# A change to a kernel

A Trainium2 kernel in raw Bass. Each change is traced through the code before it is run; then its result is given, and at the end why.

## The inputs

From the reference program:

~~~python
kernel_name = 'mk_hybrid_d1_jaxref_r8_9868c2'
~~~

The reference program's inputs, by name, type and shape:

~~~text
L0_attn_a_x: float32 [2, 1024, 128]
L0_attn_a_W_query: float32 [128, 128]
L0_attn_a_W_key: float32 [128, 128]
L0_attn_a_W_value: float32 [128, 128]
L0_attn_a_W_proj: float32 [128, 128]
L0_attn_a_b_proj: float32 [128]
L0_attn_b_in_proj_w: float32 [384, 128]
L0_attn_b_in_proj_b: float32 [384]
L0_attn_b_out_w: float32 [128, 128]
L0_attn_b_out_b: float32 [128]
L0_ffn_Wr: float32 [8, 128]
L0_ffn_br: float32 [8]
L0_ffn_Wl1: float32 [8, 128, 512]
L0_ffn_bl1: float32 [8, 512]
L0_ffn_Wl2: float32 [8, 256, 128]
L0_ffn_bl2: float32 [8, 128]
L0_ffn_biases_N: float32 [8]
~~~

## The kernel

This version passes the check below. Parts that the changes do not touch are left out, as marked.

~~~python
from contextlib import ExitStack
import concourse.bass as bass
from concourse import mybir
F32 = mybir.dt.float32
BF16 = mybir.dt.bfloat16
F32R = mybir.dt.float32r
ALU = mybir.AluOpType
ACT = mybir.ActivationFunctionType
AX = mybir.AxisListType
P = 128
BATCH, TOKENS, DIM = 2, 1024, 128
ROLL = 32
TILES = TOKENS // P
QUADS = BATCH * 2
QT = 4
QCOLS = QT * P
EPS = 1e-5
A_HEADS, A_DIM = 16, 8
GROUP = 4
GROUPS = A_HEADS // GROUP
UNITS = BATCH * GROUPS
PARTS = 3
PAIR_ROWS = PARTS * PARTS * A_DIM
MAX_ROWS_FROM = PAIR_ROWS + PARTS
SCORE_ROWS = MAX_ROWS_FROM + PARTS
VCOLS = A_DIM + 1
A_SCALE = float(A_DIM) ** -0.5
EXPERTS, HID = 8, 256
B_HEADS, B_DIM, WIN = 8, 16, 64
B_PAIRS = B_HEADS // 2
WINS_PER_QUAD = QCOLS // WIN
B_SCALE = float(B_DIM) ** -0.5
NEG_BIG = -1e30
NEG_HUGE = -3e38
STEPS = []
for _c in range(2):
    for _j in range(4 * _c + 4):
        _q = max(P * _j, QCOLS * _c)
        STEPS.append((_c, _j, _q, QCOLS * (_c + 1) - _q))
N_STEPS = len(STEPS)
DIAG = [s for s, (c, j, q, w) in enumerate(STEPS) if q == P * j]
LAST_STEP = [3, N_STEPS - 1]
ROUNDS = []
for _i in range(TILES):
    for _h in range(GROUP):
        for _kc in range(1 + (_i >= QT)):
            ROUNDS.append((_i, _h, _kc, min(QCOLS, P * (_i + 1) - QCOLS * _kc)))
N_ROUNDS = len(ROUNDS)
HALF_ROUNDS = QT * GROUP
RING = 3
AHEAD = 3
def stage_plan():
    plan = [("S1", r) for r in range(AHEAD)] + [("CTX_PREV", 1), ("MAX", 1)]
    work = sum(w for _, _, _, w in ROUNDS) / sum(GROUP * w for _, _, _, w in STEPS)
    r, done1, done2 = AHEAD, sum(ROUNDS[r][3] for r in range(AHEAD)), 0
    maxed = False
    def rounds_until(goal):
        nonlocal r, done1
        while r < N_ROUNDS and done1 < goal:
            plan.append(("S1", r))
            done1 += ROUNDS[r][3]
            r += 1
    for s in range(N_STEPS):
        for half in range(2):
            plan.append(("S2", 2 * s + half))
            done2 += 2 * STEPS[s][3]
            if half and s >= 1:
                plan.append(("PV", s - 1))
                if s - 1 == LAST_STEP[0]:
                    plan.append(("CTX_COPY", 0))
                if s - 1 == LAST_STEP[0] + 1:
                    plan.append(("CTX", 0))
            rounds_until(done2 * work)
        if not maxed and r >= HALF_ROUNDS + RING and s >= 7:
            plan.append(("MAX_NEXT", 0))
            maxed = True
    rounds_until(1 << 30)
    plan += [("PV", N_STEPS - 1), ("CTX_COPY", 1)]
    return plan
PLAN = stage_plan()
EARLY = {2: "NORM", 6: "TURN", 8: "ROUTER", 12: "ROUTER_EXP", 19: "WEIGHTS"}
ITEMS = [(n, f) for n in range(EXPERTS) for f in range(2)]
TURN_AT = 4
X_LOW_AT = 5
ROUTE_AT = 6
ROUTE_EXP_AT = 8
WEIGHTS_AT = 14
DOWN_LAG = 3
FINISH_AT = (1, 3, 5, 7)
Y_TURN_AT = DOWN_LAG + 1
Y_ADD_AT = Y_TURN_AT + 1
K_ACT, K_DVE, K_POOL = range(0, 4), range(4, 6), range(6, 8)
FIRST_QK_AT, FIRST_K_AT, FIRST_V_AT = 8, 9, 14
def b_plan():
    plan = []
    pairs = QUADS * QT
    for t in range(pairs + 5):
        c, j = t // QT + 1, t % QT
        if t < pairs:
            plan.append(("S", t))
        for kind, lag in (("T", 2), ("O", 4), ("W", 3), ("Y", 5)):
            if 0 <= t - lag < pairs:
                plan.append((kind, t - lag))
        if t < pairs:
            plan.append(("E", t))
        if t >= 5 and (t - 5) % QT == QT - 1:
            plan.append(("ADD", (t - 5) // QT))
        if c < QUADS:
            plan += [[("STEPS", 2 * QUADS + c)], [("NORM", 2 * QUADS + c)], [("QK", c), ("K_MASK", 2 * c)],
                     [("K_MASK", 2 * c + 1), ("V", c)]][j]
        plan += {13: [("STEPS", 3 * QUADS)], 14: [("NORM", 3 * QUADS)], 15: [("ROUTER", 0)],
                 17: [("ROUTER_EXP", 0)], 20: [("WEIGHTS", 0)]}.get(t, [])
    return plan
B_PLAN = b_plan()
class Chain:
    def __init__(self, eng, sem):
        self.eng, self.sem, self.n = eng, sem, 0
    def add(self, ins):
        self.n += 1
        return ins.then_inc(self.sem, 1)
    def settle(self):
        if self.n:
            self.eng.wait_ge(self.sem, self.n)
def build(nc, x, w_q, w_k, w_v, w_proj, b_proj, b_in_wt, b_in_b, b_in_b_t, b_out_wt, b_out_b,
          wr_t, br, wl1, bl1_t, wl2, bl2, biases, ident, ident_bf, causal, key_rows,
          expert_rows, head_mask, order, out):
    with ExitStack() as ctx:
        def sb(name, shape, dt=F32):
            return ctx.enter_context(nc.sbuf_tensor(name, shape, dt))
        def sem(name):
            return ctx.enter_context(nc.semaphore(name))
        q_dram = nc.dram_tensor("q_parts", [BATCH, 2, A_HEADS, 2 * PARTS - 1, A_DIM, QCOLS], BF16).ap()
        k_dram = nc.dram_tensor("k_parts", [BATCH, A_HEADS, PARTS, A_DIM, TOKENS], BF16).ap()
        xs = sb("x_rolled", [P, BATCH * TILES, DIM])
        xn = sb("x_normed", [P, QT, DIM])
        xn_t = sb("x_normed_t", [P, BATCH, TOKENS + ROLL])
        ident_s = sb("ident_s", [P, P])
        ident_b = sb("ident_b", [P, P], BF16)
        causal_s = sb("causal_s", [P, P], BF16)
        wa = sb("attn_a_weights", [P, 4, DIM])
        bproj_s = sb("bproj_s", [P, DIM])
        stats = sb("stats", [P, QT, 6])
        mv = sb("mean_var", [P, QT, 2])
        var_eps = sb("var_eps", [P, QT])
        minus_half = sb("minus_half", [P, QT])
        rstd = sb("rstd", [P, QT])
        v_s = sb("v_ones", [P, BATCH * TILES, A_HEADS, VCOLS])
        neg_max = sb("neg_max", [P, 2, GROUP, TILES])
        max_joined = sb("max_joined", [P, GROUP, QT])
        max_rest = sb("max_rest", [P, GROUP, QT])
        max_parts = sb("max_parts", [P, PARTS, GROUP, QT], BF16)
        max_t = sb("max_t", [PARTS * GROUP * QT, P], BF16)
        ctx_s = sb("ctx_s", [P, QCOLS])
        ctx_rec = sb("ctx_rec", [P, QT, GROUP])
# ... lines 155 to 164 left out
        with ExitStack() as early:
            region = early.enter_context(nc.sbuf_tensor("stacked_q_k", [P, BATCH, A_HEADS * TOKENS], F32))
            probs = early.enter_context(nc.sbuf_tensor("probs", [P, 2, GROUP, QCOLS], F32))
            scratch = early.enter_context(nc.sbuf_tensor("scratch", [P, 8, QCOLS], F32))
# ... lines 169 to 177 left out
        before = nc.sbuf_bytes_remaining
# ... lines 179 to 215 left out
        ps = ctx.enter_context(nc.psum_tensor("ps", [P, 8, QCOLS], F32))
        MISC = 7
# ... lines 218 to 283 left out
        s_y_t = sem("y_transposed")
        s_added = sem("y_added")
        s_bqk = sem("b_qk_done")
        s_bq_c = sem("b_q_copied")
# ... lines 288 to 304 left out
        def rolled(dram, b):
            full = TILES - 1
            yield (xs[:, b * TILES:b * TILES + full, :],
                   dram[b, ROLL:ROLL + full * P, :].rearrange("(t p) d -> p t d", p=P))
            yield xs[0:P - ROLL, b * TILES + full, :], dram[b, ROLL + full * P:TOKENS, :]
            yield xs[P - ROLL:P, b * TILES + full, :], dram[b, 0:ROLL, :]
        def quad_cols(c):
            return c // 2, ROLL + (c % 2) * QCOLS
        def b_banks(c):
            return (MISC, 6) if c == 0 else (0, 1)
        def norm_bank(g):
            return 0 if g in (QUADS, 3 * QUADS) else MISC
# ... lines 317 to 340 left out
        def norm_dve(dve, chain, g):
            for _ in norm_steps(dve, chain, g):
                pass
        def norm_pool(pool, g):
            pool.wait_ge(s_var, g + 1)
            if g:
                pool.wait_ge(s_normed, QT * g)
            nc.gpsimd.tensor_tensor(rstd[:], var_eps[:], minus_half[:], ALU.pow).then_inc(s_std, 1)
        def norm_pe(pe, g, bank=MISC):
            pe.wait_ge(s_normed, QT * (g + 1))
            for t in range(QT):
                ins = nc.tensor.transpose(ps[:, bank, t * P:(t + 1) * P], xn[:, t, :], ident_s[:])
            ins.then_inc(s_norm_t, 1)
        def norm_copy(act, g, r=None, bank=MISC):
            b, col = quad_cols(g % QUADS)
            act.wait_ge(s_norm_t, g + 1)
            if r is not None:
                if r >= 2:
                    act.wait_ge(s_up, 2 * len(ITEMS) * (r - 1))
                nc.scalar.copy(xh[:, r % 2, :], ps[:, bank, :]).then_inc(s_xh, 1)
            nc.scalar.copy(xn_t[:, b, col:col + QCOLS], ps[:, bank, :]).then_inc(s_xt, 1)
            if g < QUADS and g % 2:
                nc.scalar.copy(xn_t[:, b, 0:ROLL], ps[:, MISC, QCOLS - ROLL:QCOLS]).then_inc(s_xt, 1)
        PARTS_OUT = 2 * 16 * (3 * PARTS - 1)
        def xt_count(g):
            return g + 1 + (2 if g >= 3 else 1 if g >= 1 else 0)
# ... lines 367 to 383 left out
        def load_w2(sp):
            sp.wait_ge(s_wlo, 4)
            for f in range(2):
                sp.dma_start(scratch[:, 0:4, :].rearrange("p a (n f d) -> p (a n) f d", n=2, f=2)[:, :, f, :],
                             wl2[:, f * P:(f + 1) * P, :].rearrange("n h d -> h n d")).then_inc(s_w2, 16)
        W_PIECES = EXPERTS + EXPERTS // 2
        def w_piece(m):
            if m < EXPERTS:
                return scratch[:, m, :], w1_hi[:, m, :], w1_lo[:, m, :]
            e = slice(2 * (m - EXPERTS), 2 * (m - EXPERTS) + 2)
            raw = scratch[:, m - EXPERTS, :].rearrange("p (n f d) -> p n f d", n=2, f=2)
            return raw, w2_hi[:, e], w2_lo[:, e]
        def w_piece_at(u, sh):
            s, half = divmod(sh, 2)
            plain = [t for t in range(N_STEPS) if t not in DIAG]
            if u > GROUPS and half and s in plain:
                m = (u - GROUPS - 1) * len(plain) + plain.index(s)
                return m if m < W_PIECES else None
            return None
        @block.sync
        def _(sp):
# ... lines 405 to 438 left out
            for n in range(2 * UNITS):
# ... lines 440 to 446 left out
                sp.dma_start(q_rows[b][MAX_ROWS_FROM:SCORE_ROWS, half, hg * GROUP:(hg + 1) * GROUP, :]
                             .rearrange("r h (t q) -> r (h t) q", q=P), max_t[:]).then_inc(s_maxd, 16)
            sp.wait_ge(s_added, 3 * QUADS)
            for b in range(BATCH):
                for src, dst in rolled(out, b):
                    sp.dma_start(dst, src).then_inc(s_out, 16)
            sp.wait_ge(s_out, 96)
        W_ALL = 16 * 13
        @block.gpsimd
        def _(pool):
# ... lines 457 to 488 left out
            def mask_of(u, s):
                d = len(DIAG) * u + DIAG.index(s)
                pool.wait_ge(s_probs, GROUP * (N_STEPS * u + s + 1))
                tile = probs[:, s % 2, :, 0:P]
                nc.gpsimd.affine_select(out=tile, in_=tile, compare_op=ALU.is_ge, fill=0.0, base=0,
                                        pattern=[[0, GROUP], [1, P]], channel_multiplier=-1).then_inc(s_masked, 1)
            max_parts_of(0, 0)
            for u in range(UNITS):
                for kind, n in PLAN:
                    if kind == "S2" and n % 2 and n // 2 in DIAG:
                        mask_of(u, n // 2)
                    if kind == "S2" and u == UNITS - 1 and EARLY.get(n) == "NORM":
                        norm_pool(pool, QUADS)
                    if kind == "S2" and w_piece_at(u, n) is not None:
# ... lines 503 to 510 left out
            def b_k_mask(c, heads):
                pool.wait_ge(s_bk1, c + 1)
                if c >= 2:
                    pool.wait_ge(s_bs, QT * (c - 1))
                for h in heads:
                    nc.gpsimd.tensor_scalar(bk_s[:, c % 2, h, :], bk1_s, mask_s[:, h:h + 1], None, ALU.mult)\
                        .then_inc(s_bkp, 1)
            def expert_items(f_index, items):
                for i in items:
                    if f_index == QUADS - 1 and i - FIRST_K_AT - 2 in (0, 2):
                        b_k_mask(0, [K_POOL[(i - FIRST_K_AT - 2) // 2]])
                    k = len(ITEMS) * f_index + i
                    pool.wait_ge(s_gate, k + 1)
                    pool.wait_ge(s_wide_c, k // 2 + 1)
                    if k >= 2:
                        pool.wait_ge(s_lo, k - 1)
                    nc.gpsimd.tensor_tensor(hidden[:, k % 2, :], gated[:, k % 2, :], ew_wide[:, (k // 2) % 2, :],
                                            ALU.mult).then_inc(s_hid, 1)
# ... lines 529 to 536 left out
            def moe(g0, r0):
                for c in range(QUADS):
                    expert_items(r0 + c, (0, 1))
                    if c + 1 < QUADS or g0 == QUADS:
                        norm_pool(pool, g0 + c + 1)
                    expert_items(r0 + c, range(2, len(ITEMS)))
            moe(QUADS, 0)
            for kind, n in B_PLAN:
                if kind == "STEPS":
                    norm_pool(pool, n)
                if kind == "K_MASK" and n % 2 == 0:
                    b_k_mask(n // 2, K_POOL)
            moe(3 * QUADS, QUADS)
        @block.scalar
        def _(act):
            def parts_act(n):
                act.wait_ge(s_qk_psum, n + 1)
                if n >= 4:
                    act.wait_ge(s_parts_out, PARTS_OUT)
                p = part_s[:, n % 2, n // 2 % 2]
                nc.scalar.copy(p[:, 0, :], ps[:, n % 2, :]).then_inc(s_part1, 1)
            def parts_act2(n):
                act.wait_ge(s_rest, n + 1)
                nc.scalar.copy(part_s[:, n % 2, n // 2 % 2, 1, :], rest_s[:, n % 2, :]).then_inc(s_part2, 1)
            def v_act(c):
                act.wait_ge(s_v_psum, c + 1)
                nc.scalar.copy(v_s[:, c * QT:(c + 1) * QT, :, 0:A_DIM],
                               ps[:, 2 + c % 2, :].rearrange("p (t h d) -> p t h d", t=QT, h=A_HEADS)).then_inc(s_v, 1)
# ... lines 565 to 573 left out
            def max_copy(u, half):
                n = 2 * u + half
                act.wait_ge(s_maxt, n + 1)
                if n:
                    act.wait_ge(s_maxd, 16 * n)
                nc.scalar.copy(max_t[:], max_bank(ps)).then_inc(s_maxc, 1)
            def exps(u, sh):
                s, half = divmod(sh, 2)
                c, j, q, w = STEPS[s]
                k = N_STEPS * u + s
                if k >= 2 and half == 0:
                    act.wait_ge(s_pv, k - 1)
                for h in (2 * half, 2 * half + 1):
                    n = GROUP * k + h
                    act.wait_ge(s_s2, n + 1)
                    nc.scalar.activation(probs[:, s % 2, h, 0:w], ps[:, RING + n % RING, 0:w], ACT.Exp,
                                         scale=A_SCALE).then_inc(s_probs, 1)
            def ctx_copy(u, half):
                n = 2 * u + half
                act.wait_ge(s_pv, N_STEPS * u + LAST_STEP[half] + 1)
                if n:
                    act.wait_ge(s_ctx_t, n)
                nc.scalar.copy(ctx_s[:], ps[:, 6, :]).then_inc(s_ctx_copied, 1)
            def ctx_finish(b, halves=(0, 1)):
                for k in halves:
                    act.wait_ge(s_ctxf_t, 2 * b + k + 1)
                    if b and k == 0:
                        act.wait_ge(s_proj, 2)
                    bank = k if b == 0 else 6
                    nc.scalar.copy(ctx_t[:, k * QCOLS:(k + 1) * QCOLS], ps[:, bank, :]).then_inc(s_ctxf, 1)
                    if k == 0:
                        nc.scalar.copy(ctx_t[:, TOKENS:TOKENS + ROLL], ps[:, bank, 0:ROLL]).then_inc(s_ctxf, 1)
            def router_exp(g, r):
                act.wait_ge(s_rshift, r + 1)
                nc.scalar.activation(r_s[5], r_s[4], ACT.Exp).then_inc(s_rexp, 1)
            def ew_copy(r, banks=(MISC, MISC - 1)):
                act.wait_ge(s_ew_t, r + 1)
                nc.scalar.copy(ew_rows[0:PARTS * EXPERTS, r % 2, :], ew_bank(ps, banks[0])).then_inc(s_ew_c, 1)
                nc.scalar.copy(ew_t[0:EXPERTS, r % 2, :], ps[0:EXPERTS, banks[1], :]).then_inc(s_ew_c, 1)
            max_copy(0, 0)
            for u in range(UNITS):
                for kind, n in PLAN:
                    if kind == "S2":
                        exps(u, n)
                        m = w_piece_at(u, n)
                        if m is not None:
# ... lines 620 to 624 left out
                            nc.scalar.copy(hi, raw).then_inc(s_whi, 1)
                        early = EARLY.get(n) if u == UNITS - 1 else None
                        if early == "TURN":
                            norm_copy(act, QUADS, 0, 0)
                        if early == "ROUTER_EXP":
                            router_exp(QUADS, 0)
                        if early == "WEIGHTS":
                            ew_copy(0, (0, 1))
                    if kind == "MAX":
# ... lines 634 to 640 left out
            def b_q_copy(c):
                act.wait_ge(s_bqk, 2 * c + 1)
                if c >= 2:
                    act.wait_ge(s_bs, QT * (c - 1))
                nc.scalar.activation(bq_s[:, c % 2, :], ps[:, b_banks(c)[0], :], ACT.Identity, bias=b_bin[:, 0:1])\
                    .then_inc(s_bq_c, 1)
            def b_k_copy(c):
                act.wait_ge(s_bqk, 2 * c + 2)
                if c:
                    act.wait_ge(s_bkp, len(K_POOL) * c)
                    act.wait_ge(s_bkd, len(K_DVE) * c)
                nc.scalar.activation(bk1_s, ps[:, b_banks(c)[1], :], ACT.Identity, bias=b_bin[:, 1:2]).then_inc(s_bk1, 1)
            def b_k_mask(c, heads):
                for h in heads:
                    nc.scalar.activation(bk_s[:, c % 2, h, :], ps[:, b_banks(c)[1], :], ACT.Identity,
                                         bias=mask_bias[:, h:h + 1], scale=mask_s[:, h:h + 1]).then_inc(s_bk_c, 1)
            def high(k):
                act.wait_ge(s_hid, k + 1)
                if k >= 3:
                    act.wait_ge(s_down, k - 2)
                nc.scalar.copy(hid_hi[:, k % 3, :], hidden[:, k % 2, :]).then_inc(s_hi, 1)
            def expert_items(f, pieces):
                for i, (n, half) in enumerate(ITEMS):
# ... lines 664 to 675 left out
                    nc.scalar.activation(silu_s[:, k % 2, :], ps[:, 2 * (k % 2), :], ACT.Silu,
                                         bias=bl1_s[:, n, half:half + 1]).then_inc(s_silu, 1)
                    if i or f % QUADS:
                        high(k - 1)
                    if i in pieces:
                        pieces[i]()
            def y_copy(f):
                act.wait_ge(s_down, len(ITEMS) * (f + 1))
                if f:
                    act.wait_ge(s_y_t, f)
                nc.scalar.copy(y_s, ps[:, 5, :]).then_inc(s_y_c, 1)
            def moe(g0, r0):
                for c in range(QUADS):
                    pieces = {}
                    if c + 1 < QUADS:
                        pieces = {TURN_AT: lambda c=c: norm_copy(act, g0 + c + 1, r0 + c + 1),
                                  ROUTE_EXP_AT: lambda c=c: router_exp(g0 + c + 1, r0 + c + 1),
                                  WEIGHTS_AT: lambda c=c: ew_copy(r0 + c + 1)}
                    elif g0 == QUADS:
                        pieces = {TURN_AT: lambda: norm_copy(act, 2 * QUADS), FIRST_QK_AT: lambda: b_q_copy(0),
                                  FIRST_K_AT: lambda: b_k_copy(0)}
                        for h in K_ACT:
                            pieces[FIRST_K_AT + 1 + h] = lambda h=h: b_k_mask(0, [h])
                    if r0 + c == 0:
                        pieces[FINISH_AT[0]] = lambda: ctx_finish(1, (0,))
                        pieces[FINISH_AT[1]] = lambda: ctx_finish(1, (1,))
                    expert_items(r0 + c, pieces)
                high(len(ITEMS) * (r0 + QUADS) - 1)
                y_copy(r0 + QUADS - 1)
            act.wait_ge(s_late, 1)
            moe(QUADS, 0)
            def b_exp(p):
                act.wait_ge(s_bshift, p + 1)
                nc.scalar.activation(b_p[:, p % 3], b_p[:, p % 3], ACT.Exp, scale=B_SCALE).then_inc(s_bexp, 1)
            def b_pt_copy(p):
                act.wait_ge(s_bpt, p + 1)
                if p >= 2:
                    act.wait_ge(s_bo, p - 1)
                nc.scalar.copy(b_pt[:, p % 2], ps[:, 4, :].rearrange("p (g q) -> p g q", g=B_PAIRS)).then_inc(s_bpt_c, 1)
            def b_ot_copy(p):
                act.wait_ge(s_bot, p + 1)
                if p >= 2:
                    act.wait_ge(s_by, p - 1)
                nc.scalar.copy(b_ot[:, p % 2, :], ps[:, MISC, 0:P]).then_inc(s_bot_c, 1)
            for kind, n in B_PLAN:
                if kind == "NORM":
                    norm_copy(act, n, QUADS if n == 3 * QUADS else None, norm_bank(n))
                if kind == "QK":
                    b_q_copy(n)
                    b_k_copy(n)
                if kind == "K_MASK":
                    b_k_mask(n // 2, K_ACT[2 * (n % 2):2 * (n % 2) + 2])
                if kind == "E":
# ... lines 729 to 731 left out
                if kind == "O":
                    b_ot_copy(n)
                if kind == "ROUTER_EXP":
                    router_exp(3 * QUADS, QUADS)
                if kind == "WEIGHTS":
                    ew_copy(QUADS, (0, 1))
            moe(3 * QUADS, QUADS)
        @block.vector
        def _(dve):
# ... lines 741 to 751 left out
            def row_max(u, r):
                i, h, kc, w = ROUNDS[r]
                n = N_ROUNDS * u + r
                dve.wait_ge(s_s1, n + 1)
                if u and r == 0:
                    dve.wait_ge(s_maxp, 2 * u)
                nc.vector.tensor_reduce(neg_max[:, kc, h, i:i + 1], ps[:, n % RING, 0:w], AX.X, ALU.max,
                                        negate=True).then_inc(s_s1_read, 1)
                if r == N_ROUNDS - 1:
                    dve.wait_ge(s_s1_read, n + 1)
                    nc.vector.tensor_tensor(max_joined[:], neg_max[:, 0, :, QT:TILES], neg_max[:, 1, :, QT:TILES],
                                            ALU.min).then_inc(s_joined, 1)
# ... lines 764 to 779 left out
            def project(b, halves=(0, 1)):
                for k in halves:
                    c = 2 * b + k
                    dve.wait_ge(s_proj, c + 1)
                    x4 = xs[:, c * QT:(c + 1) * QT, :]
                    chain.settle()
                    nc.vector.tensor_tensor(x4, ps[:, k + 1 if b == 0 else 6, :].rearrange("p (t d) -> p t d", t=QT), x4, ALU.add)\
                        .then_inc(s_proj_read, 1)
                    dve.wait_ge(s_proj_read, c + 1)
                    chain.add(nc.vector.tensor_tensor(x4, x4, bproj_s[:].unsqueeze(1).to_broadcast([P, QT, DIM]), ALU.add))
            def x_low_steps(g, r):
                b, col = quad_cols(g % QUADS)
                dve.wait_ge(s_xt, xt_count(g))
                dve.wait_ge(s_xh, r + 1)
                if r >= 2:
                    dve.wait_ge(s_up, 2 * len(ITEMS) * (r - 1))
                nc.vector.tensor_tensor(xl[:, r % 2, :], xn_t[:, b, col:col + QCOLS], xh[:, r % 2, :].bitcast(F32),
                                        ALU.subtract).then_inc(s_xl, 1)
                yield
# ... lines 799 to 890 left out
            def route(g, r, bank=MISC):
                for _ in route_steps(g, r, bank):
                    pass
            for r in range(N_ROUNDS):
                row_max(0, r)
            for u in range(UNITS):
                for kind, n in PLAN:
# ... lines 898 to 901 left out
                    if kind == "CTX_PREV" and u % GROUPS:
                        ctx_norm(u - 1, 1)
                    early = EARLY.get(n) if kind == "S2" and u == UNITS - 1 else None
                    if early == "NORM":
                        norm_dve(dve, chain, QUADS)
                    if early == "ROUTER":
                        dve.wait_ge(s_w, W_ALL)
                        for _ in x_low_steps(QUADS, 0):
# ... lines 910 to 915 left out
            def low(k):
                dve.wait_ge(s_hi, k + 1)
                if k >= 3:
                    dve.wait_ge(s_down, k - 2)
                nc.vector.tensor_tensor(hid_lo[:, k % 3, :], hidden[:, k % 2, :], hid_hi[:, k % 3, :].bitcast(F32),
                                        ALU.subtract).then_inc(s_lo, 1)
            def b_v(c):
                for k in range(2):
                    dve.wait_ge(s_bv, 2 * c + k + 1)
                    if c >= 2:
                        dve.wait_ge(s_bo, QT * (c - 1))
                    for e in range(2):
                        lanes = slice(WIN * e, WIN * (e + 1))
                        src = ps[lanes, b_banks(c)[k], :].rearrange("p (w g e d) -> p w g e d", w=4, g=B_PAIRS, e=2)[:, :, :, e, :]
                        bias = b_bv[lanes, :].rearrange("p (g e d) -> p g e d", g=B_PAIRS, e=2)[:, :, e, :]
                        for w in range(4):
                            nc.vector.tensor_tensor(b_vbd[lanes, c % 2, 4 * k + w, :, e * B_DIM:(e + 1) * B_DIM],
                                                    src[:, w], bias, ALU.add).then_inc(s_bv_c, 1)
            def b_k_mask(c, heads):
                dve.wait_ge(s_bk1, c + 1)
                if c >= 2:
                    dve.wait_ge(s_bs, QT * (c - 1))
                for h in heads:
                    nc.vector.tensor_scalar(bk_s[:, c % 2, h, :], bk1_s, mask_s[:, h:h + 1], None, ALU.mult)\
                        .then_inc(s_bkd, 1)
            def expert_items(f, between):
                def take(i):
                    for steps, first, count in between:
                        if i >= first:
                            for _ in range(count):
                                if next(steps, "end") == "end":
                                    break
                for i, (n, half) in enumerate(ITEMS):
# ... lines 949 to 953 left out
                    nc.vector.scalar_tensor_tensor(out=gated[:, k % 2, :], in0=ps[:, 2 * (k % 2) + 1, :],
                                                   scalar=bl1_s[:, n, 2 + half:3 + half], in1=silu_s[:, k % 2, :],
                                                   op0=ALU.add, op1=ALU.mult).then_inc(s_gate, 1)
                    take(i)
                    if i or f % QUADS:
                        low(k - 1)
                        take(i)
                    if i == Y_ADD_AT and f % QUADS:
                        y_add(f - 1)
                    if f == 0 and i in FINISH_AT[2:]:
                        project(1, (FINISH_AT.index(i) - 2,))
                    if f == QUADS - 1 and i - FIRST_K_AT - 1 in range(len(K_DVE)):
                        b_k_mask(0, [K_DVE[i - FIRST_K_AT - 1]])
                    if f == QUADS - 1 and i == FIRST_V_AT + 1:
                        b_v(0)
                for steps, _, _ in between:
                    for _ in steps:
                        pass
            def y_add(f):
                dve.wait_ge(s_y_t, f + 1)
                x4 = xs[:, (f % QUADS) * QT:(f % QUADS + 1) * QT, :]
                chain.settle()
                nc.vector.tensor_tensor(x4, ps[:, 6, :].rearrange("p (t d) -> p t d", t=QT), x4, ALU.add)\
                    .then_inc(s_added, 1)
                dve.wait_ge(s_added, f + 1 + (QUADS if f >= QUADS else 0))
            def moe(g0, r0):
                for c in range(QUADS):
                    between = []
                    if c + 1 < QUADS:
                        between = [(norm_steps(dve, chain, g0 + c + 1), 0, 2),
                                   (x_low_steps(g0 + c + 1, r0 + c + 1), X_LOW_AT, 1),
                                   (route_steps(g0 + c + 1, r0 + c + 1), ROUTE_AT, 2)]
                    elif g0 == QUADS:
                        between = [(norm_steps(dve, chain, 2 * QUADS), 0, 2)]
                    expert_items(r0 + c, between)
                low(len(ITEMS) * (r0 + QUADS) - 1)
                y_add(r0 + QUADS - 1)
            dve.wait_ge(s_late, 1)
            moe(QUADS, 0)
            def b_shift(p, take):
                dve.wait_ge(s_bs, p + 1)
                s = ps[:, 2 + p % 2, :].rearrange("p (h k) -> p h k", h=B_HEADS)
                if p >= 3:
                    dve.wait_ge(s_bpt, p - 2)
                chain.add(nc.vector.tensor_reduce(b_mx[:, p % 2], s, AX.X, ALU.max))
                max_at = chain.n
                take(1)
                dve.wait_ge(s_dve, max_at)
                nc.vector.tensor_tensor(b_p[:, p % 3], s, b_mx[:, p % 2].unsqueeze(2).to_broadcast([P, B_HEADS, WIN]),
                                        ALU.subtract).then_inc(s_bshift, 1)
            def b_sums(p, take):
                dve.wait_ge(s_bexp, p + 1)
                if p >= 4:
                    dve.wait_ge(s_bo_n, p - 3)
                chain.add(nc.vector.tensor_reduce(b_sum[:, p % 4], b_p[:, p % 3], AX.X, ALU.add))
                sum_at = chain.n
                take(2)
                dve.wait_ge(s_dve, sum_at)
                chain.add(nc.vector.reciprocal(b_rec[:, p % 4], b_sum[:, p % 4]))
                rec_at[p] = chain.n
            rec_at = {}
            def b_norm(p):
                dve.wait_ge(s_bo, p + 1)
                dve.wait_ge(s_dve, rec_at[p])
                if p >= 2:
                    dve.wait_ge(s_bot, p - 1)
                nc.vector.tensor_tensor(b_o[:, p % 2, :].rearrange("p (h d) -> p h d", h=B_HEADS),
                                        ps[:, 6, 0:DIM].rearrange("p (h d) -> p h d", h=B_HEADS),
                                        b_rec[:, p % 4].unsqueeze(2).to_broadcast([P, B_HEADS, B_DIM]),
                                        ALU.mult).then_inc(s_bo_n, 1)
            def b_add(c):
                dve.wait_ge(s_by, QT * (c + 1))
                x4 = xs[:, c * QT:(c + 1) * QT, :]
                chain.settle()
                chain.add(nc.vector.scalar_tensor_tensor(out=x4, in0=ps[:, 5, :].rearrange("p (t d) -> p t d", t=QT),
                                                         scalar=2.0, in1=x4, op0=ALU.mult, op1=ALU.add))
                chain.settle()
                nc.vector.tensor_tensor(x4, x4, b_bout.unsqueeze(1).to_broadcast([P, QT, DIM]), ALU.add)\
                    .then_inc(s_added, 1)
                dve.wait_ge(s_added, QUADS + c + 1)
            steps = iter(())
            def take(count):
                for _ in range(count):
                    next(steps, None)
            for kind, n in B_PLAN:
                if kind == "STEPS":
                    steps = norm_steps(dve, chain, n)
                if kind in ("NORM", "WEIGHTS"):
                    for _ in steps:
                        pass
                if kind == "ROUTER":
                    for _ in x_low_steps(3 * QUADS, QUADS):
                        pass
                    steps = route_steps(3 * QUADS, QUADS, 0)
                if kind == "V":
                    b_v(n)
                if kind == "K_MASK" and n % 2 == 0:
                    b_k_mask(n // 2, K_DVE)
                if kind == "S":
                    b_shift(n, take)
                    if n:
                        b_sums(n - 1, take)
                if kind == "T" and n == QUADS * QT - 2:
                    b_sums(n + 1, take)
                if kind == "W":
                    b_norm(n)
                    take(2)
                if kind == "ADD":
                    b_add(n)
            moe(3 * QUADS, QUADS)
        @block.tensor
        def _(pe):
            pe.wait_ge(s_const, 48)
            pe.wait_ge(s_wa, 80)
            pe.wait_ge(s_ctx_clear, 1)
            for b in range(BATCH):
                for g in (2 * b, 2 * b + 1):
                    if g:
                        pe.wait_ge(s_xt, xt_count(g - 1))
                    norm_pe(pe, g)
                pe.wait_ge(s_xt, xt_count(2 * b + 1))
                for k in range(2):
                    cols = xn_t[:, b, k * QCOLS:(k + 1) * QCOLS]
                    for s in range(2):
                        n = 4 * b + 2 * k + s
                        if n >= 2:
                            pe.wait_ge(s_rest, n - 1)
                        nc.tensor.matmul(ps[:, n % 2, :], wa[:, s, :], cols, start=True, stop=True).then_inc(s_qk_psum, 1)
                    c = 2 * b + k
                    if c >= 2:
                        pe.wait_ge(s_v, c - 1)
                    for t in range(QT):
                        ins = nc.tensor.matmul(ps[:, 2 + c % 2, t * P:(t + 1) * P], cols[:, t * P:(t + 1) * P],
                                               wa[:, 2, :], start=True, stop=True)
                    ins.then_inc(s_v_psum, 1)
            pe.wait_ge(s_v, QUADS)
            pe.wait_ge(s_ones, 1)
            def score_queries(u, r):
                i, h, kc, w = ROUNDS[r]
                b, hg = divmod(u, GROUPS)
                n = N_ROUNDS * u + r
                if r == 0:
                    pe.wait_ge(s_rows[u], 16 * 9)
                    pe.wait_ge(s_fixed, 16 * 2 * BATCH)
                if n >= RING:
                    pe.wait_ge(s_s1_read, n - RING + 1)
                diagonal = kc == i // QT
                ins = nc.tensor.matmul(ps[:, n % RING, 0:w],
                                       q_rows[b][0:MAX_ROWS_FROM, i // QT, hg * GROUP + h, i % QT * P:(i % QT + 1) * P],
# ... lines 1103 to 1107 left out
            def turn_max(u, half):
                n = 2 * u + half
                pe.wait_ge(s_maxp, n + 1)
                if half == 0 and u:
                    pe.wait_ge(s_ctx_n, 2 * (u - 1) + 1)
                if half and u:
                    pe.wait_ge(s_ctx_n, 2 * u)
                if n:
                    pe.wait_ge(s_maxc, n)
                nc.tensor.transpose(max_bank(ps), max_parts[:].rearrange("p a h t -> p (a h t)"), ident_b[:])\
                    .then_inc(s_maxt, 1)
            def score_keys(u, sh):
                s, pair = divmod(sh, 2)
                c, j, q, w = STEPS[s]
                b, hg = divmod(u, GROUPS)
                if sh == 0:
# ... lines 1124 to 1132 left out
            def weigh_values(u, s):
                c, j, q, w = STEPS[s]
                b, hg = divmod(u, GROUPS)
                pe.wait_ge(s_probs, GROUP * (N_STEPS * u + s + 1))
                if s in DIAG:
                    pe.wait_ge(s_masked, len(DIAG) * u + DIAG.index(s) + 1)
                if j == 0 and (u or c):
                    pe.wait_ge(s_ctx_copied, 2 * u + c)
                for h in range(GROUP):
# ... lines 1142 to 1145 left out
            def turn_ctx(u, half):
                n = 2 * u + half
                pe.wait_ge(s_ctx_copied, n + 1)
                if n:
                    pe.wait_ge(s_ctx_n, n)
                if half == 0:
                    pe.wait_ge(s_maxc, 2 * u + 2)
                else:
                    pe.wait_ge(s_maxc, min(2 * u + 3, 2 * UNITS))
                for t in range(QT):
                    ins = nc.tensor.transpose(ps[:, MISC, t * P:(t + 1) * P], ctx_s[:, t * P:(t + 1) * P], ident_s[:])
                ins.then_inc(s_ctx_t, 1)
            def turn_context(b, k, bank):
                for t in range(QT):
                    ins = nc.tensor.transpose(ps[:, bank, t * P:(t + 1) * P], ctx_tok[:, k * QT + t, :], ident_s[:])
                ins.then_inc(s_ctxf_t, 1)
            def project_context(b, k, bank):
                for t in range(QT):
                    col = ROLL + (k * QT + t) * P
                    ins = nc.tensor.matmul(ps[:, bank, t * P:(t + 1) * P], ctx_t[:, col:col + P], wa[:, 3, :],
                                           start=True, stop=True)
                ins.then_inc(s_proj, 1)
            def finish_batch_0():
                pe.wait_ge(s_ctx_n, 2 * GROUPS)
                pe.wait_ge(s_s1_read, N_ROUNDS * (GROUPS + 1))
                for k in range(2):
                    turn_context(0, k, k)
                pe.wait_ge(s_ctxf, 3)
                for k in range(2):
                    project_context(0, k, k + 1)
                pe.wait_ge(s_proj_read, 2)
            def finish_batch_1(step):
                k = step % 2
                if step == 0:
                    pe.wait_ge(s_ctx_n, 4 * GROUPS)
                if step < 2:
                    if step:
                        pe.wait_ge(s_ctxf, 3 + 2)
                    turn_context(1, k, 6)
                else:
                    if k == 0:
                        pe.wait_ge(s_ctxf, 3 + 3)
                    else:
                        pe.wait_ge(s_proj_read, 2 + 1)
                    project_context(1, k, 6)
            def router(g, r, bank=MISC):
                b, col = quad_cols(g % QUADS)
                pe.wait_ge(s_xt, xt_count(g))
                for t in range(QT):
                    ins = nc.tensor.matmul(ps[:, bank, t * EXPERTS:(t + 1) * EXPERTS],
                                           xn_t[:, b, col + t * P:col + (t + 1) * P], wr_s, start=True, stop=True)
                ins.then_inc(s_router, 1)
            def turn_weights(g, r, banks=(MISC, MISC - 1)):
                pe.wait_ge(s_ew, r + 1)
                rows = ew_bank(ps, banks[0])
                for t in range(QT):
                    nc.tensor.transpose(rows[:, t * P:(t + 1) * P], ew_parts[:, t].rearrange("p q n -> p (q n)"), ident_b[:])
                if r == 1:
                    pe.wait_ge(s_proj_read, 4)
                if r >= QUADS or r % QUADS >= 2:
                    pe.wait_ge(s_added, max(r - 1, QUADS) + QUADS if r >= QUADS else r - 1)
                for t in range(QT):
                    ins = nc.tensor.transpose(ps[0:EXPERTS, banks[1], t * P:(t + 1) * P], r_s[8][:, t, :], ident_s[:])
                ins.then_inc(s_ew_t, 1)
            for r in range(N_ROUNDS):
                score_queries(0, r)
                if r == HALF_ROUNDS + RING:
                    turn_max(0, 0)
            for u in range(UNITS):
                for kind, n in PLAN:
                    if kind == "S1" and u + 1 < UNITS:
                        score_queries(u + 1, n)
                    if kind == "S2":
                        score_keys(u, n)
                    if kind == "PV":
                        weigh_values(u, n)
                    if kind == "MAX":
                        turn_max(u, 1)
                    if kind == "MAX_NEXT" and u + 1 < UNITS:
                        turn_max(u + 1, 0)
                    if kind == "CTX":
                        turn_ctx(u, 0)
                    if kind == "CTX_PREV" and u % GROUPS:
                        turn_ctx(u - 1, 1)
                    early = EARLY.get(n) if kind == "S2" and u == UNITS - 1 else None
                    if early == "TURN":
                        norm_pe(pe, QUADS, 0)
                    if early == "ROUTER":
                        pe.wait_ge(s_w, W_ALL)
                        router(QUADS, 0, 1)
                    if early == "WEIGHTS":
                        turn_weights(QUADS, 0, (0, 1))
                if u % GROUPS == GROUPS - 1:
                    turn_ctx(u, 1)
                if u == GROUPS - 1:
                    finish_batch_0()
            def products(dst, w_hi, w_lo, v_hi, v_lo, start, stop):
                nc.tensor.matmul(dst, w_lo, v_hi, start=start, stop=False)
                nc.tensor.matmul(dst, w_hi, v_lo, start=False, stop=False)
                return nc.tensor.matmul(dst, w_hi, v_hi, start=False, stop=stop)
            def expert_items(f, pieces):
                pe.wait_ge(s_ew_c, 2 * (f + 1))
                pe.wait_ge(s_xl, f + 1)
                def down(k):
                    i = k % len(ITEMS)
                    n, half = ITEMS[i]
                    pe.wait_ge(s_lo, k + 1)
                    products(ps[:, 5, :], w2_hi[:, n, half, :], w2_lo[:, n, half, :], hid_hi[:, k % 3, :],
                             hid_lo[:, k % 3, :], False, i == len(ITEMS) - 1).then_inc(s_down, 1)
                for i, (n, half) in enumerate(ITEMS):
                    k = len(ITEMS) * f + i
                    if half == 0:
                        if k:
                            pe.wait_ge(s_wide_c, k // 2)
                        nc.tensor.matmul(ps[:, 4, :], exp_rows[:, n, :], ew_rows[0:PARTS * EXPERTS, f % 2, :],
                                         start=True, stop=True).then_inc(s_wide, 1)
                    if k >= 2:
                        pe.wait_ge(s_gate, k - 1)
                    for s in range(2):
                        h = s * HID + half * P
                        products(ps[:, 2 * (k % 2) + s, :], w1_hi[:, n, h:h + P], w1_lo[:, n, h:h + P],
                                 xh[:, f % 2, :], xl[:, f % 2, :], True, True).then_inc(s_up, 1)
                    if i == DOWN_LAG:
                        if f:
                            pe.wait_ge(s_y_c, f)
                        nc.tensor.matmul(ps[:, 5, :], bl2_s[0:EXPERTS, :], ew_t[0:EXPERTS, f % 2, :], start=True, stop=False)
                    if i >= DOWN_LAG or f % QUADS:
                        down(k - DOWN_LAG)
                    if i == Y_TURN_AT and f % QUADS:
                        finish_y(f - 1)
                    if f == 0 and i in FINISH_AT:
                        finish_batch_1(FINISH_AT.index(i))
                    if i in pieces:
                        pieces[i]()
                if f % QUADS == QUADS - 1:
                    for k in range(len(ITEMS) * (f + 1) - DOWN_LAG, len(ITEMS) * (f + 1)):
                        down(k)
                    finish_y(f)
            def b_qk(c):
                b, col = quad_cols(c)
                pe.wait_ge(s_xt, xt_count(2 * QUADS + c))
                if c >= 2:
                    pe.wait_ge(s_bv_c, 16 * c)
                if c == 0:
                    pe.wait_ge(s_added, QUADS - 1)
                for s in range(2):
                    nc.tensor.matmul(ps[:, b_banks(c)[s], :], b_win[:, s * DIM:(s + 1) * DIM],
                                     xn_t[:, b, col:col + QCOLS], start=True, stop=True).then_inc(s_bqk, 1)
            def b_v(c):
                b, col = quad_cols(c)
                for k in range(2):
                    if k == 0:
                        pe.wait_ge(s_bq_c, c + 1)
                    else:
                        pe.wait_ge(s_bk1, c + 1)
                        pe.wait_ge(s_bk_c, len(K_ACT) * (c + 1))
                    for w in range(4):
                        at_col = col + (4 * k + w) * WIN
                        for e in range(2):
                            ins = nc.tensor.matmul(ps[WIN * e:WIN * (e + 1), b_banks(c)[k], w * P:(w + 1) * P],
                                                   xn_t[:, b, at_col:at_col + WIN], b_win[:, 2 * DIM:3 * DIM],
                                                   start=True, stop=True)
                    ins.then_inc(s_bv, 1)
            def finish_y(f):
                pe.wait_ge(s_y_c, f + 1)
                if f == QUADS - 1:
                    pe.wait_ge(s_bv_c, 16)
                if f % QUADS < QUADS - 1:
                    pe.wait_ge(s_ew_c, 2 * (f + 2))
                for t in range(QT):
                    ins = nc.tensor.transpose(ps[:, 6, t * P:(t + 1) * P], y_s[:, t * P:(t + 1) * P], ident_s[:])
                ins.then_inc(s_y_t, 1)
            def moe(g0, r0):
                for c in range(QUADS):
                    pieces = {}
                    if c + 1 < QUADS:
                        pieces = {TURN_AT: lambda c=c: norm_pe_after(pe, g0 + c + 1, r0 + c),
                                  ROUTE_AT - 1: lambda c=c: router(g0 + c + 1, r0 + c + 1),
                                  WEIGHTS_AT: lambda c=c: turn_weights(g0 + c + 1, r0 + c + 1)}
                    elif g0 == QUADS:
                        pieces = {TURN_AT: lambda c=c: norm_pe_after(pe, g0 + c + 1, r0 + c),
                                  FIRST_QK_AT: lambda: b_qk(0), FIRST_V_AT: lambda: b_v(0)}
                    expert_items(r0 + c, pieces)
            def norm_pe_after(pe, g, r):
                pe.wait_ge(s_ew_c, 2 * (r + 1))
                norm_pe(pe, g)
# ... lines 1332 to 1348 left out
            def turn_probs(p):
                pe.wait_ge(s_bexp, p + 1)
                if p:
                    pe.wait_ge(s_bpt_c, p)
                for g2 in range(B_PAIRS):
                    ins = nc.tensor.transpose(ps[:, 4, g2 * P:(g2 + 1) * P],
                                              b_p[:, p % 3, 2 * g2:2 * g2 + 2, :].rearrange("p h k -> p (h k)"), ident_s[:])
                ins.then_inc(s_bpt, 1)
            def weigh(p):
                c, t = divmod(p, QT)
                pe.wait_ge(s_bpt_c, p + 1)
                pe.wait_ge(s_bv_c, 16 * c + 16)
                if p:
                    pe.wait_ge(s_bo_n, p)
                for g2 in range(B_PAIRS):
                    for e in range(2):
                        ins = nc.tensor.matmul(ps[WIN * e:WIN * (e + 1), 6, g2 * 32:(g2 + 1) * 32],
                                               b_pt[:, p % 2, g2, WIN * e:WIN * (e + 1)], b_vbd[:, c % 2, 2 * t + e, g2, :],
                                               start=True, stop=True)
                ins.then_inc(s_bo, 1)
            def turn_out(p, free):
                pe.wait_ge(s_bo_n, p + 1)
                if p:
                    pe.wait_ge(s_bot_c, p)
                pe.wait_ge(s_xt, free)
                nc.tensor.transpose(ps[:, MISC, 0:P], b_o[:, p % 2, :], ident_s[:]).then_inc(s_bot, 1)
            def out_proj(p):
                c, t = divmod(p, QT)
                pe.wait_ge(s_bot_c, p + 1)
                if t == 0:
                    pe.wait_ge(s_added, QUADS + c)
                nc.tensor.matmul(ps[:, 5, t * DIM:(t + 1) * DIM], b_ot[:, p % 2, :], b_wout,
                                 start=True, stop=True).then_inc(s_by, 1)
            turned, free = 0, xt_count(2 * QUADS)
            for kind, n in B_PLAN:
                if kind == "NORM":
                    if n < 3 * QUADS and turned:
                        pe.wait_ge(s_bot_c, turned)
# ... lines 1387 to 1389 left out
                    free = xt_count(n)
                if kind == "QK":
                    b_qk(n)
                if kind == "V":
# ... lines 1394 to 1403 left out
                if kind == "Y":
                    out_proj(n)
                if kind == "ROUTER":
                    router(3 * QUADS, QUADS, 0)
                if kind == "WEIGHTS":
                    turn_weights(3 * QUADS, QUADS, (0, 1))
            moe(3 * QUADS, QUADS)
def max_bank(ps):
    return ps[0:PARTS * GROUP * QT, 7, 0:P // 2].bitcast(BF16)
def ew_bank(ps, bank):
    return ps[0:PARTS * EXPERTS, bank, 0:QCOLS // 2].bitcast(BF16)
def constants():
    import numpy as np
    def bf(a):
        bits = np.ascontiguousarray(a, np.float32).view(np.uint32)
        return ((bits + 0x7FFF + ((bits >> 16) & 1)) >> 16).astype(np.uint16)
    def split(a):
        parts = []
        for _ in range(PARTS):
            parts.append(bf(a))
            a = a - (parts[-1].astype(np.uint32) << 16).view(np.float32)
        return np.stack(parts)
# ... lines 1426 to 1435 left out
    return {
        "ident": np.eye(P, dtype=np.float32), "ident_bf": bf(np.eye(P)), "causal": causal,
        "key_rows": key_rows, "expert_rows": bf(rows.reshape(PARTS * EXPERTS, EXPERTS, P)), "head_mask": mask,
        "order": np.tile(np.arange(EXPERTS, 0, -1, dtype=np.float32), (P, 1)),
    }
def kernel(**inputs):
# ... lines 1442 to 1458 left out
    for name, v in arrays.items():
        v = np.ascontiguousarray(v)
        feed[f"in_{name}"] = v
        ap = nc.dram_tensor(f"in_{name}", v.shape, mybir.dt.from_np(v.dtype), kind="ExternalInput").ap()
        args[name] = ap.bitcast(BF16) if v.dtype == np.uint16 else ap
    out = nc.dram_tensor("out_x", (BATCH, TOKENS, DIM), F32, kind="ExternalOutput").ap()
# ... lines 1465 to 1468 left out
~~~

## The check

Each version is built for the chip and then run in the instruction-level simulator with its race detector on. The run must end, and the outputs must be finite and agree with the reference within bounds. A version can fail by a data race, a semaphore race, a deadlock, NaN or inf, wrong values, a read of memory that it has not written, or a refusal by the build. The simulator fills memory that was never written with NaN and refuses most reads of bytes that still belong to an earlier tile.

## Change 1, to the kernel above

~~~diff
--- before.py
+++ after.py
@@ -92,7 +92,7 @@
 K_ACT, K_DVE, K_POOL = range(0, 4), range(4, 6), range(6, 8)
 FIRST_QK_AT, FIRST_K_AT, FIRST_V_AT = 8, 9, 14
 def b_plan():
-    plan = []
+    plan = [("STEPS", 2 * QUADS + 1)]
     pairs = QUADS * QT
     for t in range(pairs + 5):
         c, j = t // QT + 1, t % QT
@@ -106,10 +106,12 @@
         if t >= 5 and (t - 5) % QT == QT - 1:
             plan.append(("ADD", (t - 5) // QT))
         if c < QUADS:
-            plan += [[("STEPS", 2 * QUADS + c)], [("NORM", 2 * QUADS + c)], [("QK", c), ("K_MASK", 2 * c)],
+            plan += [[], [("NORM", 2 * QUADS + c)], [("QK", c), ("K_MASK", 2 * c)],
                      [("K_MASK", 2 * c + 1), ("V", c)]][j]
-        plan += {13: [("STEPS", 3 * QUADS)], 14: [("NORM", 3 * QUADS)], 15: [("ROUTER", 0)],
-                 17: [("ROUTER_EXP", 0)], 20: [("WEIGHTS", 0)]}.get(t, [])
+            if j == QT - 1 and c + 1 < QUADS:
+                plan.append(("STEPS", 2 * QUADS + c + 1))
+        plan += {9: [("STEPS", 3 * QUADS)], 12: [("NORM", 3 * QUADS), ("ROUTER", 0)],
+                 15: [("ROUTER_EXP", 0)], 19: [("WEIGHTS", 0)]}.get(t, [])
     return plan
 B_PLAN = b_plan()
 class Chain:
@@ -997,7 +999,7 @@
                     dve.wait_ge(s_bpt, p - 2)
                 chain.add(nc.vector.tensor_reduce(b_mx[:, p % 2], s, AX.X, ALU.max))
                 max_at = chain.n
-                take(1)
+                take(2)
                 dve.wait_ge(s_dve, max_at)
                 nc.vector.tensor_tensor(b_p[:, p % 3], s, b_mx[:, p % 2].unsqueeze(2).to_broadcast([P, B_HEADS, WIN]),
                                         ALU.subtract).then_inc(s_bshift, 1)
@@ -1057,7 +1059,7 @@
                     b_sums(n + 1, take)
                 if kind == "W":
                     b_norm(n)
-                    take(2)
+                    take(3)
                 if kind == "ADD":
                     b_add(n)
             moe(3 * QUADS, QUADS)
@@ -1202,7 +1204,7 @@
                     nc.tensor.transpose(rows[:, t * P:(t + 1) * P], ew_parts[:, t].rearrange("p q n -> p (q n)"), ident_b[:])
                 if r == 1:
                     pe.wait_ge(s_proj_read, 4)
-                if r >= QUADS or r % QUADS >= 2:
+                if r > QUADS or 2 <= r < QUADS:
                     pe.wait_ge(s_added, max(r - 1, QUADS) + QUADS if r >= QUADS else r - 1)
                 for t in range(QT):
                     ins = nc.tensor.transpose(ps[0:EXPERTS, banks[1], t * P:(t + 1) * P], r_s[8][:, t, :], ident_s[:])
@@ -1268,6 +1270,8 @@
                     if i == DOWN_LAG:
                         if f:
                             pe.wait_ge(s_y_c, f)
+                        if f == QUADS:
+                            pe.wait_ge(s_added, 2 * QUADS)
                         nc.tensor.matmul(ps[:, 5, :], bl2_s[0:EXPERTS, :], ew_t[0:EXPERTS, f % 2, :], start=True, stop=False)
                     if i >= DOWN_LAG or f % QUADS:
                         down(k - DOWN_LAG)
~~~

### Trace

1. Hunks, in order.
 - b_plan start: `plan = [("STEPS", 2 * QUADS + 1)]` puts STEPS 9 first. It touches Vector's `steps` and Pool's norm_pool(9).
 - b_plan tail: STEPS 10 and 11 move to the ends of t=3 and t=7. STEPS 12 moves from t=13 to t=9, NORM 12 from 14 to 12, ROUTER from 15 to 12, ROUTER_EXP from 17 to 15 and WEIGHTS from 20 to 19. This touches `xn`, `xn_t`, `xh`, `xl`, banks 0 and 1, s_var, s_std, s_normed, s_norm_t, s_xt, s_rshift, s_rexp, s_ew.
 - b_shift: take(1) becomes take(2).
 - W branch: take(2) becomes take(3).
 - turn_weights: the s_added wait no longer applies at r=4.
 - PE expert_items: at i=3 with f=4 there is a new wait s_added >= 8 before the bank 5 matmul.

2. STEPS/NORM pairing. The plan now holds STEPS 9 at the start, NORM 9 at t=1, STEPS 10 at t=3, NORM 10 at t=5, STEPS 11 at t=7, NORM 11 at t=9 and then STEPS 12 in the same t=9. NORM 11 is appended before the dictionary entry, so Vector's `for _ in steps: pass` empties generator 11 before `steps = norm_steps(dve, chain, 12)`. At t=11, c+1 = 4, so no fourth STEPS appears. No generator is dropped half used.

3. Data of the earlier norms. Norm 9 reads `xs` quad 1, last changed by y_add(1) in the first moe. Norm 12 reads quad 0 after b_add(0). ADD 0 falls at t=8 (t-5 = 3), and b_add ends with `dve.wait_ge(s_added, QUADS + c + 1)`, that is 5. STEPS 12 at t=9 follows on the same queue, so the updated rows are read.

4. Pool order. For STEPS 12, Pool runs norm_pool(12) (s_var >= 13, s_normed >= 48) and then K_MASK 6 at t=10. Could K_MASK 6 be held back while Vector needs it? scores(12) at t=12 needs those keys, and b_shift(12) waits s_bs >= 13 before NORM 12 flushes anything. Vector must therefore issue the variance step by its takes alone. Each of t=10 and t=11 gives 2 (b_shift) + 2 (b_sums) + 3 (W) = 7, so 14 takes.
 norm_steps is left out. Its work before s_var is statistics over four tiles plus an epsilon add. In the first moe x_low waits on the finished norm at i=5, after about 20 takes, which bounds the whole generator. Fourteen is ample for the front part if each tile costs about two steps, but the exact count is unseen. STEPS 9, 10 and 11 are flushed by NORM before the next even K_MASK, so they raise no such question.

5. Bank 0 at NORM 12. norm_bank(12) is 0, and b_v(3) on Vector at t=11 reads bank 0 (`b_banks(3)` is (0, 1)). Formerly STEPS 12 came after V 3 on Vector. Now up to 14 takes occur before b_v(3), so s_normed may reach 52 before the read. norm_pe itself waits only `s_normed, QT * (g + 1)`.
 Other PE waits at t=12: weigh(9) asks s_bv_c >= 48, turn_out(8) asks s_bo_n >= 9, and both are met before b_v(3). The guard would have to stand in lines 1387 to 1389, between the s_bot_c wait and `free = xt_count(n)`. Those lines also contain the norm_pe call. Printed b_qk guards the same reuse with `pe.wait_ge(s_bv_c, 16 * c)`. The point cannot be settled from printed lines. The Trainium skill's PSUM page makes an unguarded overlap of PE writes and Vector reads on one bank and quadrant a collision, so this is a real exposure if no wait is there.

6. NORM 12 consumers. Act's norm_copy(12, r=4) waits s_norm_t >= 13 and s_up >= 96, then writes xh slot 0 and `xn_t` quad 0. The old quad 0 readers, b_qk(0) and b_v(0), precede the transposes on PE, whose matmuls complete in program order (the skill's TensorE page). PE router(12) waits xt_count(12) = 15, which comes after Act's read of bank 0. Vector's x_low waits s_xt and s_xh >= 5. turn_out at t=13 waits s_xt 15, which Act posts before its t=13 work. These are ordered.

7. Route steps against Act. ROUTER is at t=12, so takes run 7 at t=13 and 7 at t=14, then two inside b_shift(15) ahead of its subtract: 16 before s_bshift reaches 16. Act runs E 15 before ROUTER_EXP in t=15, since E is appended earlier, and b_exp(15) waits s_bshift >= 16. If the generator waits on s_rexp within its first 16 takes, Vector waits for Act's router_exp and Act waits for Vector.
 The moe bounds only s_rshift. Act does router_exp at i=8 and Vector has given 4+4+4 = 12 takes by then, so the shift is issued by take 12. Where the s_rexp wait stands is in route_steps, which is left out: either directly after the shift, or after selection steps that do not need the exponential. This is the sharpest scheduling risk.

8. turn_weights at r=4. The old condition waited s_added >= 8 for r=4. With WEIGHTS at t=19, b_add(3) comes at t=20 and needs out_proj(15), which PE issues after turn_weights; the old wait would have been a cycle. Its removal avoids that. Banks (0, 1) at t=19: bank 0 holds the routed logits, already consumed before s_ew >= 5, and bank 1's last b_v(3) read precedes the route on Vector and is covered by weigh's s_bv_c >= 64 wait for pairs 12 to 15, at t=15 onward.

9. The new wait. At f=4, i=3, PE waits s_added >= 8 before writing bank 5. b_add(3) posts the eighth increment at t=20 on Vector, before moe(12, 4), from out_proj results PE has already issued. No cycle, and b_add's read of bank 5 is protected. Banks 2 and 3 were last read by b_shift(15), long before. Bank 0 and 1 use by item 0 follows s_ew_c >= 10.

10. Chain use in the larger takes. b_shift records `max_at = chain.n` before take(2) and waits that number afterwards; b_sums does the same. More chain increments in between only raise s_dve. Values are unaffected.

11. Weighing. All printed orderings hold, and the removed wait is replaced where bank 5 needs it. Three places rest on unseen lines: the number of takes norm_steps needs before s_var (a hang if over 14), the position of the s_rexp wait in route_steps (a hang if early) and the s_bv_c guard before norm_pe(12) (a race if absent). The riskiest new access is the bank 0 transpose of norm 12; the nearest printed parallel is b_qk's s_bv_c wait. No fault is shown by printed lines, so the forecast is a pass with considerable doubt, a deadlock being the likeliest failure.

Verdict before the run: it passes the check (chance of passing: 56 in 100).

### Result

The version passed the check.

## Why change 1 passed

A near version deadlocked:

~~~text
DeadlockException: Deadlock detected!
simulate(): machine quiescent with 19 timeline(s) still parked — deadlock:
  Core 0: DVE waits for PE, PE waits for DVE.
  Core 0: DVE is stuck at I-5688 (EventSemaphore, just before kernel.py:1030): b_y_done (Sem192) is 15 and must be >= 16. PE I-10503 (Matmult, kernel.py:1382) would add 1, but comes 4 instructions after I-10498, where PE is stuck.
  Core 0: PE is stuck at I-10498 (Matmult, kernel.py:1210): y_added (Sem174) is 7 and must be >= 8. DVE I-5691 (TensorTensor, kernel.py:1033) would add 1, but comes 2 instructions after I-5688, where DVE is stuck; 4 more instructions would add to it.
[cut]
~~~

From that version to this one:

~~~diff
--- before.py
+++ after.py
@@ -1205,5 +1205,5 @@
                 if r == 1:
                     pe.wait_ge(s_proj_read, 4)
-                if r >= QUADS or r % QUADS >= 2:
+                if r > QUADS or 2 <= r < QUADS:
                     pe.wait_ge(s_added, max(r - 1, QUADS) + QUADS if r >= QUADS else r - 1)
                 for t in range(QT):
@@ -1271,4 +1271,6 @@
                         if f:
                             pe.wait_ge(s_y_c, f)
+                        if f == QUADS:
+                            pe.wait_ge(s_added, 2 * QUADS)
                         nc.tensor.matmul(ps[:, 5, :], bl2_s[0:EXPERTS, :], ew_t[0:EXPERTS, f % 2, :], start=True, stop=False)
                     if i >= DOWN_LAG or f % QUADS:
~~~

The place where it could most easily have broken is `turn_weights(3 * QUADS, QUADS, (0, 1))`, now at t=19. Tensor issues it before `out_proj(15)`, which the plan puts at t=20.

In the near version, r = 4 still met `r >= QUADS`, so Tensor waited for `s_added` >= max(3, 4) + 4 = 8. The eighth increment comes from `b_add(3)`, which first waits `s_by` >= 16. The sixteenth `s_by` comes from `out_proj(15)`, behind the wait on Tensor's own queue. The message shows this cycle: y_added is 7, b_y_done is 15, and I-10503 is 4 instructions after the stuck I-10498.

`if r > QUADS or 2 <= r < QUADS:` exempts r = 4. At t=20 the earlier plan issued `out_proj(15)` first, so the same wait could be met.

Dropping the wait is safe for banks 0 and 1, which `y_add` and `b_add` do not read. `b_add(3)` reads bank 5. The new `pe.wait_ge(s_added, 2 * QUADS)` stands before the write of bank 5, after `out_proj(15)`. It is also covered one item earlier: at k = 66, `s_gate` >= 65 needs a Vector instruction that follows `b_add(3)`. The deciding rule, that a queue cannot pass its own unmet wait, comes from the code and the message.

The trace in hindsight. The forecast was right. Step 8 decided it: it names the exact cycle of the near version, `out_proj(15)` behind the wait, and step 9 checks the replacement wait. One detail of step 9 is loose: `ps[:, 2 + p % 2, :]` makes `b_shift(14)` the last reader of bank 2 and `b_shift(15)` of bank 3 only; its conclusion holds. 

Steps 4, 5 and 7 rested on left-out lines. For the simulator, the pass settles their doubts: 14 takes suffice for `norm_pool(12)`, no race on bank 0 was reported between `b_v(3)` and the transposes of norm 12, and the `s_rexp` wait does not block the 16 takes before the subtract of `b_shift(15)`. Which unseen line does each is still not printed, and the pass settles nothing about bank 0 on the chip.

To carry over. When a step with a semaphore wait is moved earlier in a plan shared by several engines, check that the instruction feeding that semaphore does not now depend on something later in the same queue. If the wait is dropped, find every buffer it also protected and the wait that orders each one now.
